# A change to a kernel

A Trainium2 kernel in raw Bass. Each change is traced through the code before it is run; then its result is given, and at the end why.

## The inputs

From the reference program:

~~~python
kernel_name = 'mk_macaron_d1_jaxref_r4_257eb4'
_drawn_inputs = setup_inputs
def setup_inputs(seed: int=0):
    np.random.seed(seed)
    _w = jnp.asarray
    def _L0_attn_setup():
        import jax, jax.numpy as jnp
        import numpy as np
        MASK_VAL = -1000000000.0
        D_MODEL = 256
        N_HEADS = 16
        key = jax.random.key(seed)
        ks = jax.random.split(key, 7)
        b, n, d = (2, 512, D_MODEL)
        def xavier(k, shape):
            fan_in, fan_out = (shape[1], shape[0])
            lim = float(np.sqrt(6.0 / (fan_in + fan_out)))
            return jax.random.uniform(k, shape, jnp.float32, -lim, lim)
        return {'x': jax.random.normal(ks[0], (b, n, d), jnp.float32), 'Wq': xavier(ks[1], (d, d)), 'bq': jnp.zeros((d,), jnp.float32), 'Wkv': xavier(ks[2], (2 * d, d)), 'bkv': jnp.zeros((2 * d,), jnp.float32), 'Wo': xavier(ks[3], (d, d)), 'bo': jnp.zeros((d,), jnp.float32)}
    _L0_attn_in = _L0_attn_setup()
    def _L0_ffn_setup():
        import jax, jax.numpy as jnp
        import numpy as np
        CAPACITY_FACTOR = 1.25
        key = jax.random.key(seed)
        ks = jax.random.split(key, 6)
        B, S, H, E = (4, 1024, 256, 8)
        scale = 1.0 / np.sqrt(H)
        return {'tokens': jax.random.normal(ks[0], (B, S, H), dtype=jnp.float32), 'gate_w': jax.random.normal(ks[1], (E, H), dtype=jnp.float32) * scale, 'w1': jax.random.normal(ks[2], (E, H, H), dtype=jnp.float32) * scale, 'b1': jax.random.normal(ks[3], (E, H), dtype=jnp.float32) * 0.01, 'w2': jax.random.normal(ks[4], (E, H, H), dtype=jnp.float32) * scale, 'b2': jax.random.normal(ks[5], (E, H), dtype=jnp.float32) * 0.01}
    _L0_ffn_in = _L0_ffn_setup()
    _d = {'L0_attn_x': _L0_attn_in['x'], 'L0_attn_Wq': _L0_attn_in['Wq'], 'L0_attn_bq': _L0_attn_in['bq'], 'L0_attn_Wkv': _L0_attn_in['Wkv'], 'L0_attn_bkv': _L0_attn_in['bkv'], 'L0_attn_Wo': _L0_attn_in['Wo'], 'L0_attn_bo': _L0_attn_in['bo'], 'L0_ffn_gate_w': _L0_ffn_in['gate_w'], 'L0_ffn_w1': _L0_ffn_in['w1'], 'L0_ffn_b1': _L0_ffn_in['b1'], 'L0_ffn_w2': _L0_ffn_in['w2'], 'L0_ffn_b2': _L0_ffn_in['b2']}
    _x0 = _d['L0_attn_x']
    _d['L0_attn_x'] = jax.random.normal(jax.random.fold_in(jax.random.key(seed), 1), (8, 1024, 256), dtype=_x0.dtype)
    del _x0
    return _d
def setup_inputs(seed=0):
    import zlib
    import numpy as np
    out = dict(_drawn_inputs(seed))
    spreads = {'L0_attn_bq': (0.0, 0.8), 'L0_attn_bkv': (0.0, 0.1), 'L0_attn_bo': (0.0, 0.1)}
    factors = {}
    for name, (base, spread) in spreads.items():
        noise = np.random.default_rng([zlib.crc32(name.encode()), seed]).standard_normal(out[name].shape)
        drawn = base * np.exp(spread * noise) if base else spread * noise
        out[name] = jnp.asarray(drawn.astype(out[name].dtype))
    for name, factor in factors.items():
        out[name] = (out[name] * factor).astype(out[name].dtype)
    return out
~~~

## The kernel

This version passes the check below. Parts that the changes do not touch are left out, as marked.

~~~python
import concourse.bass as bass
from concourse import mybir
from collections import namedtuple
from contextlib import ExitStack
FP32 = mybir.dt.float32
BF16 = mybir.dt.bfloat16
INT32 = mybir.dt.int32
ALU = mybir.AluOpType
ACT = mybir.ActivationFunctionType
AX = mybir.AxisListType
B, S, D = 8, 1024, 256
H, HD = 16, 16
HG, NG = 4, 4
P = 128
TB = S // P
NT = B * TB
DC = D // P
CW = 512
CT = CW // P
NCH = B * S // CW
TOP2_EARLY = (B - 1) * TB - CT
LOADS = 4
E = 8
CAP = int(1.25 * B * S / E)
EPS = 1e-5
KROWS = 6 * HD
MPARTS = 3
MROWS = MPARTS * HG
VW = HD + 1
BIG = 3.0e38
NU = 48
TOP2_OPS = 12
NGRP = NU // HG
RUNS = ((0, 3, 0), (3, 2, 1), (5, 1, 2))
STACK_DMAS = len(RUNS) + sum(times for _, times, _ in RUNS)
PLACE = {
    "v": (5, 9, 18, 21), "otr3": (1, 12), "qk3": (15, 24), "x_norm": (8, 24), "xt": (27, 30, 38, 44),
    "bo": (8, 20, 28, 36), "ont": (1, 10, 20, 30), "wo": (7, 16, 25, 36), "otr0": (13, 33), "qk0": (4, 23),
# ... lines 39 to 48 stand in the diff
MFIN_PARTS = (4, 5)
OEV_AT = 0
EARLY = 15
def group_shape(g):
    if g < CT:
        return 0, g, g * P, True
    jb = g - CT
    return 1, jb, max(0, jb - CT) * P, jb >= CT
def score_banks():
    place, n = {}, 0
    for g in range(NGRP):
        width = CW - group_shape(g)[2]
        share = CW // width
        for h in range(HG):
            place[g, h] = (n + h // share, h % share, share, width)
        n += HG // share
    return place, n
SCORE_BANKS, NSB = score_banks()
def exps_through(g):
    return SCORE_BANKS[g, HG - 1][0] + 1
def exps_before(i):
    return i - 2 if i >= 3 else max(j for j in range(NSB) if j % 3 == i) + 1 - NSB
def max_units():
    full = [(ib, h, 0, CW, False) for ib in range(CT, TB) for h in range(HG)]
    diag = [(ib, h, ib // CT * CW, (ib % CT + 1) * P, True) for ib in range(TB) for h in range(HG)]
    out = diag[:len(full)]
    for f, d in zip(full, diag[len(full):]):
# ... lines 76 to 78 left out
HALF_UNITS = (CT * HG, NU)
def step_plan(hg, prev, nxt, spec):
    extra = {}
    def put(u, *events):
        extra.setdefault(u, []).extend(events)
# ... lines 84 to 88 left out
    def project():
        hq = (hg + NG - 1) % NG
        for c, u in enumerate(PLACE[f"qk{hq}"]):
            put(u, ("use", "qk", hq, c))
            put(u + Q2_LAG, ("q2", hq, c))
            put(u + Q3_LAG, ("q3", hq, c))
    def heads_out():
        hq = (hg + NG - 1) % NG
        for c, u in enumerate(PLACE[f"otr{hq}"]):
            put(u, ("use", "otr", hq, c))
    def gate_jobs(c):
        norm, *units = PLACE[f"gate{c}"]
        norm_jobs("last", c, norm)
        for u, job in zip(units, (("xg", c, 0), ("xg", c, 1), ("lg", c), ("lt", c, "last"))):
            put(u, ("use",) + job)
    if hg > 0 or prev:
        heads_out()
    if prev if hg == 0 else nxt:
        project()
    if hg == 0:
        if prev:
            for j, u in enumerate(PLACE["v"]):
                put(u, ("use", "v", j))
        if nxt:
            for c, u in enumerate(PLACE["x_norm"]):
                norm_jobs("next", c, u)
            for i, u in enumerate(PLACE["xt"]):
                put(u, ("use", "xt", i // 2, i % 2))
    if hg == 1:
        for i, u in enumerate(PLACE["bo"]):
            put(u, ("bo", i))
        if prev:
            for j in range(4):
                put(PLACE["ont"][j], ("use", "ont", j))
                put(PLACE["wo"][j], ("use", "wo", j, "last"))
            put(PLACE["wo"][-1] + 2, ("out",))
    if hg >= 2 and prev:
        gate_jobs(hg - 2)
    if hg >= 2 and nxt and spec:
        for u, what in zip(PLACE["before"][hg - 2], ("lg0", "lt0")):
            put(u, ("use", what, hg - 2))
    if hg == 1 and spec:
        put(PLACE["xload"], ("xload",))
    if not nxt and spec:
        if hg == 1:
            for k in range(TOP2_OPS):
                put(PLACE["top0"][0] + PLACE["top0"][1] * k, ("top0", k))
        if hg == 2:
            put(PLACE["count0"], ("count0",))
            put(PLACE["total0"], ("use", "total0"))
    if hg == NG - 1 and not nxt:
        for u, job in zip(PLACE["end"], (("otr", 3, 0), ("ont", 0), ("wo", 0, "this"), ("ont", 1),
                                                 ("wo", 1, "this"))):
            put(u, ("use",) + job)
        put(PLACE["end"][-1] + 2, ("outs", 0))
        norm_jobs("this", 0, NU - 1 - NORM_LAG - NORM_STEP * (CT - 1))
        put(PLACE["top2"], ("top2",))
    if hg < NG - 1 or nxt:
        for c in range(2):
            for k in range(MFIN_PARTS[c]):
                put(HALF_UNITS[c] - EARLY + k, ("mfin", c, k))
            put(PLACE["mtr"][hg][c], ("use", "mtr", c))
    plan = []
    for g in range(NGRP):
        for h in range(HG):
            plan.append(("st", g, h))
            if h == 0 and not (hg == 0 and not prev and g < 2):
                plan.append(("pv", (g - 2) % NGRP))
            if h == OEV_AT and g in (1, CT + 1) and not (hg == 0 and not prev and g == 1):
                plan.append(("oev", int(g == 1)))
            u = HG * g + h + EARLY
            ahead = 1 + u // NU
            if hg + ahead < NG or nxt:
                plan.append(("s", ahead, u % NU))
            plan += extra.get(HG * g + h, [])
    return [(hg,) + e for e in plan]
def batch_plan(prev, nxt, spec):
    return [e for hg in range(NG) for e in step_plan(hg, prev, nxt, spec)]
def prologue_plan(spec):
    def project(hq, c):
        return [(3, "use", "qk", hq, c), (3, "q2", hq, c), (3, "q3", hq, c)]
    def norm(c):
        return ([(3, "lnstat", "next", c, t) for t in range(CT)] + [(3, "lnaggr", "next", c)]
                + [(3, "lnnorm", "next", c, t) for t in range(CT)])
# ... lines 173 to 183 stand in the diff
                plan += [(3, "mfin", c, k) for k in range(MFIN_PARTS[c])]
# ... lines 185 to 193 stand in the diff
        return (0, "use") + a
    def side(*a):
        return (0, "side") + a
    def pair(j):
        tiles = (2 * j, 2 * j + 1)
        return ([(0, "lnstat", "pair", 1, t) for t in tiles] + [(0, "lnaggr", "pair", j)]
                + [(0, "lnnorm", "pair", 1, t) for t in tiles])
    plan = [(0, "pv", NGRP - 2), (0, "pv", NGRP - 1), (0, "oev", 1), use("otr", 3, 1), side(0, "xg", 0), use("ont", 2),
            side(1, "xg", 1), use("wo", 2, "last"), (0, "outs", 1), side(2, "lg"), use("ont", 3), side(3, "lt"),
            use("wo", 3, "last"), (0, "outs", 2)]
    return (plan + pair(0) + [use("xg", 1, 0)] + pair(1) + [(0, "top2b",)]
# ... lines 205 to 211 stand in the diff
    return sum(e[1] == kind for e in plan)
def make_sections(spec):
    before = {"use": 0, "lnaggr": 0, "lnnorm": 0}
    out = []
    for plan, times, b in ((prologue_plan(spec), 1, -1), (batch_plan(False, True, spec), 1, 0),
                           (batch_plan(True, True, spec), B - 2, 1), (batch_plan(True, False, spec), 1, B - 1),
                           (epilogue_plan(), 1, B)):
        out.append((plan, times, b, dict(before)))
        for k in before:
            before[k] += times * count(plan, k)
    return out, before
PLANS = [make_sections(spec) for spec in (False, True)]
def walk(sig, handle):
    for plan, times, b0, start in PLANS[sig.spec][0]:
        for i in range(times):
            seen = {k: start[k] + i * count(plan, k) for k in start}
            for hg, kind, *a in plan:
                def n(k, more=0):
                    return seen[k] + more
# ... lines 231 to 233 left out
def wait(eng, sem, value):
    if not isinstance(value, int) or value > 0:
        eng.wait_ge(sem, value)
def program(nc, x, wqk_t, wv_t, wo_t, bqk, bv, bo, gate_t, w1_t, b1, w2_t, b2, out):
    with ExitStack() as ctx:
# ... lines 239 to 241 left out
        def pb(name):
            return ctx.enter_context(nc.psum_tensor(name, [P, CW], FP32))
        def sem(name):
            return ctx.enter_context(nc.semaphore(name))
        x_all = sb("x_all", [P, NT, D])
        w_qk = sb("w_qk", [P, DC, NG, P])
        w_v = sb("w_v", [P, DC, D])
        w_o = sb("w_o", [P, DC, D])
        w_gate = sb("w_gate", [P, DC, 32])
        qk_bias = sb("qk_bias", [P, NG])
        qk_scale = sb("qk_scale", [P, 1])
        v_bias = sb("v_bias", [P, DC])
        bo_row = sb("bo_row", [P, 1, D])
        ident = sb("ident", [P, P])
        ident16 = sb("ident16", [P, P], BF16)
        causal = sb("causal", [P, CW], BF16)
# ... lines 258 to 261 left out
        xn = sb("xn", [P, CT, D])
        x_t = sb("x_t", [P, DC, S])
        xg_t = sb("xg_t", [P, DC, CW])
        qk32 = sb("qk32", [P, CW])
        parts = sb("parts", [P, 2, 3, CW], BF16)
        q_stack = sb("q_stack", [P, NG, HG, S], BF16)
        k_stack = sb("k_stack", [P, NG, HG, S], BF16)
        v_aug = sb("v_aug", [P, TB, H, VW])
        probs = sb("probs", [P, 2, HG, CW])
        o_raw = sb("o_raw", [P, S])
        sum_inv = sb("sum_inv", [P, CT * HG, 1])
        o_tok = sb("o_tok", [P, TB, D])
        o_t = sb("o_t", [P, DC, 2 * P])
        max_diag = sb("max_diag", [P, 2, HG, TB])
        max_full = sb("max_full", [P, 2, HG, CT])
        max_rest = sb("max_rest", [P, HG, CT])
        max_parts = sb("max_parts", [P, MPARTS, HG, TB], BF16)
        row_of_head = sb("row_of_head", [32, HG, 1], BF16)
        lg_t = sb("lg_t", [P, P])
        logits = [sb(f"logits{layer}", [P, NT, E]) for layer in range(2)]
# ... lines 282 to 290 left out
        tables = (gate_tables([probs[:, 0, i, :] for i in range(3)], probs[:, 0, 3, :]),
                  gate_tables([x_t[:, 0, 0:CW], x_t[:, 0, CW:S], x_t[:, 1, 0:CW]], x_t[:, 1, CW:S]))
        moe_space = q_stack[:, :, :, :].rearrange("p g h s -> p (g h s)").bitcast(FP32)
        w1_e = moe_space[:, 0:512].rearrange("p (c f) -> p c f", c=DC)
        w2_e = moe_space[:, 512:1024].rearrange("p (c f) -> p c f", c=DC)
        b2_e = moe_space[:, 1024:1280].rearrange("p (t f) -> p t f", t=1)
        b1_e = moe_space[:, 1280:1282]
        hidden = moe_space[:, 2048:3072].rearrange("p (c t) -> p c t", c=DC)
        hidden_e = moe_space[:, 3072:4096].rearrange("p (c t) -> p c t", c=DC)
        y_e = moe_space[:, 4096:5120].rearrange("p (t f) -> p t f", t=CT)
        st_bank = [pb(f"st{i}") for i in range(3)]
        s_bank = [pb(f"s{i}") for i in range(3)]
# ... lines 303 to 308 stand in the diff
        gate_weight_in = sem("gate_weight_in")
        bias_scaled = sem("bias_scaled")
        consts_ready = sem("consts_ready")
        consts_step = sem("consts_step")
        x_in = [sem(f"x_in{i}") for i in range(LOADS)]
        max_rows_ready = sem("max_rows_ready")
        first, again = (Walk(spec, [sem(f"parts_out{i}_{run}") for i in range(2)],
                             [sem(f"stack_in{i}_{run}") for i in range(NG)],
                             *(sem(f"{name}_{run}") for name in WALK_SEMS))
                        for run, spec in (("first", True), ("again", False)))
# ... lines 319 to 330 left out
        STACK_IN = 16 * STACK_DMAS
# ... lines 332 to 337 left out
        def x_tiles(t0, n):
            return x_all[:, bass.ds(t0, n), :]
        def row_out(t, width):
            return misc[:, t * width:(t + 1) * width]
        def vector_stats(t, tile):
            nc.vector.bn_stats(stats[:, t, :], x_tiles(tile, 1)[:, 0, :])
        def vector_aggregate(eng, tiles=range(CT)):
# ... lines 345 to 348 left out
        def vector_normalise(t, tile, dst=xn):
            return nc.vector.tensor_scalar(dst[:, t, :], x_tiles(tile, 1)[:, 0, :], mean_var[:, t, 0:1],
                                           rstd[:, t:t + 1], ALU.subtract, ALU.mult)
        def pool_rstd(eng, fenced, value, t0=0, t1=CT):
            nc.gpsimd.tensor_scalar_add(rstd[:, t0:t1], mean_var[:, t0:t1, 1], EPS).then_inc(fenced, 1)
            eng.wait_ge(fenced, value)
            return nc.gpsimd.tensor_tensor(rstd[:, t0:t1], rstd[:, t0:t1], neg_half[:, t0:t1], ALU.pow)
        moe_rstd_sum = [sem(f"moe_rstd_sum{i}") for i in range(2)]
        def tensor_gate_logits(bank, xt):
            for dc in range(DC):
                for t in range(CT):
                    last = nc.tensor.matmul(bank[32 * t:32 * t + 32, 0:P], w_gate[:, dc, :],
                                            xt[:, dc, t * P:(t + 1) * P], start=dc == 0, stop=dc == DC - 1)
            return last
        def tensor_transpose_tiles(dst, src, t0):
            for dc in range(DC):
                for t in range(2):
                    i = 2 * dc + t
                    last = nc.tensor.transpose(dst[:, i * P:(i + 1) * P],
                                               src[:, t0 + t, dc * P:(dc + 1) * P], ident[:, :])
            return last
        def pair_view(bank):
            return bank[:, :].rearrange("p (c t) -> p c t", c=DC)
        def logits_view(bank):
            return bank[:, 0:P].rearrange("p (t e) -> p t e", t=CT)[:, :, 0:E]
# ... lines 374 to 393 left out
        def run(eng, attention, moe, idle, ready):
            attention(first)
# ... lines 396 to 403 left out
        def _(eng):
            def load_x(chunk, landed):
                eng.dma_start(x_tiles(chunk * CT, CT), x[chunk * CT:(chunk + 1) * CT, :, :].rearrange("t p d -> p t d"))\
                   .then_inc(landed, 16)
            for k in range(LOADS):
                load_x(k, x_in[k])
            def moe_sync(layer):
                def expert(c, e):
                    eng.wait_ge(baton[layer], moe_value(c, e, 0))
                    passed(eng, "sync")
                    for dst, src in ((w1_e, w1_t[bass.ds(e, 1), :, :].rearrange("e (c p) f -> p (e c) f", p=P)),
                                     (w2_e, w2_t[bass.ds(e, 1), :, :].rearrange("e (c p) f -> p (e c) f", p=P)),
                                     (b1_e, b1[bass.ds(e, 1), :].rearrange("e (c p) -> p (e c)", p=P)),
                                     (b2_e, b2[bass.ds(e, 1), :].partition_broadcast(P))):
                        eng.dma_start(dst, src).then_inc(moe_weights_in[layer], 16)
                moe_experts(eng, layer, None, None, expert)
            def handle(sig, b, n, hg, kind, *a):
                if kind == "q3":
                    hq, c = a
                    m = (4, hq if hg == 0 else hq + NG)
                    eng.wait_ge(sig.part3_ready, lin(b, 2 * m[0], 2 * m[1] + c + 1))
                    if c == 0:
                        wait(eng, sig.stack_in[hq], lin(b, STACK_IN, 0 if hg == 0 else STACK_IN))
# ... lines 427 to 433 stand in the diff
                        for r, times, part in RUNS:
                            rows = slice(r * HD, (r + times) * HD)
                            eng.dma_start(q_stack[rows, hq, :, :].rearrange("r h c -> r (h c)"),
                                          part_dram[hq, 0, 0:times, :, :].rearrange("k (d h) c -> (k d) (h c)", h=HG))\
                               .then_inc(sig.stack_in[hq], 16)
                            for copy in range(times):
                                rows = slice((r + copy) * HD, (r + copy + 1) * HD)
                                eng.dma_start(k_stack[rows, hq, :, :].rearrange("r h c -> r (h c)"),
                                              part_dram[hq, 1, part, :, :].rearrange("(d h) c -> d (h c)", h=HG))\
                                   .then_inc(sig.stack_in[hq], 16)
# ... lines 444 to 448 left out
                elif kind == "outs":
                    t0, tiles = ((0, CT), (CT, 2), (CT + 2, 2))[a[0]]
                    eng.wait_ge(sig.misc_free, n("use", 1))
                    eng.dma_start(out[(B - 1) * TB + t0:(B - 1) * TB + t0 + tiles, :, :].rearrange("t p d -> p t d"),
                                  x_tiles((B - 1) * TB + t0, tiles)).then_inc(sig.out_written, 16)
                elif kind == "out":
                    eng.wait_ge(sig.misc_free, n("use", 1))
                    eng.dma_start(out[bass.ds(b * TB - TB, TB), :, :].rearrange("t p d -> p t d"),
                                  x_tiles(b * TB - TB, TB)).then_inc(sig.out_written, 16)
            def attention(sig):
                walk(sig, handle)
                eng.wait_ge(sig.out_written, 16 * (B + 2))
# ... lines 461 to 472 left out
        def _(eng):
            nc.gpsimd.memset(ident[:, :], 0.0)
# ... lines 475 to 480 left out
            nc.gpsimd.affine_select(out=ident[:, :], in_=ident[:, :], compare_op=ALU.not_equal, fill=1.0,
                                    base=0, pattern=[[-1, P]], channel_multiplier=1)
            nc.gpsimd.affine_select(out=causal[:, CW - P:CW], in_=causal[:, CW - P:CW], compare_op=ALU.is_ge,
                                    fill=-BIG, base=0, pattern=[[-1, P]], channel_multiplier=1)
            nc.gpsimd.memset(qk_scale[0:HG * HD, :], HD ** -0.5)
            for e in range(E):
                nc.gpsimd.memset(rank[:, 0, e:e + 1], float(E - e))
            nc.gpsimd.memset(v_aug[:, :, :, HD:VW], 1.0).then_inc(consts_step, 1)
            eng.wait_ge(consts_step, 2)
            for k in range(MPARTS):
                nc.gpsimd.affine_select(out=row_of_head[:, :, :], in_=row_of_head[:, :, :],
                                        compare_op=ALU.not_equal, fill=-1.0, base=-HG * k,
                                        pattern=[[-1, HG], [0, 1]], channel_multiplier=1).then_inc(max_rows_ready, 1)
                eng.wait_ge(max_rows_ready, k + 1)
            nc.gpsimd.tensor_copy(ident16[:, :], ident[:, :]).then_inc(consts_ready, 1)
# ... lines 496 to 501 left out
            def handle(sig, b, n, hg, kind, *a):
                if kind == "st":
                    g, h = a
                    if h == HG - 1 and group_shape(g)[3]:
                        eng.wait_ge(sig.exp_done, lin(b, NSB * NG, NSB * hg + exps_through(g)))
                        now = probs[:, g % 2, :, 0:P]
                        nc.gpsimd.affine_select(out=now, in_=now, compare_op=ALU.is_ge, fill=0.0, base=0,
                                                pattern=[[0, HG], [1, P]], channel_multiplier=-1)\
                            .then_inc(sig.sel_done, 1)
                elif kind == "lnaggr":
                    eng.wait_ge(sig.stats_ready, n("lnaggr", 1))
                    part = (2 * a[1], 2 * a[1] + 2) if a[0] == "pair" else (0, CT)
                    pool_rstd(eng, sig.rstd_sum, n("lnaggr", 1), *part).then_inc(sig.rstd_ready, 1)
                elif kind == "use" and a[0] == "qk":
                    hq, c = a[1:]
                    m = hq if hg == 0 else hq + NG
                    wait(eng, sig.part3_ready, lin(b, 2 * NG, 2 * m + c))
                    eng.wait_ge(sig.misc_free, n("use", 2))
                    nc.gpsimd.tensor_tensor(qk32[:, :], qk32[:, :], parts[:, c, 0, :], ALU.subtract)\
                        .then_inc(sig.rest_ready, 1)
                elif kind == "q3":
                    hq, c = a
                    m = hq if hg == 0 else hq + NG
# ... lines 525 to 527 left out
                elif kind == "bo":
                    eng.wait_ge(sig.xn_ready, n("lnnorm"))
                    now = x_tiles(b * TB + 2 * a[0], 2)
                    nc.gpsimd.tensor_tensor(now, now, bo_row[:, :, :].to_broadcast([P, 2, D]), ALU.add)\
                        .then_inc(sig.bo_added, 1)
            def attention(sig):
                nc.gpsimd.sem_inc(sig.misc_free, 1)
# ... lines 535 to 540 left out
        def _(eng):
            for dst, src in ((w_qk[:, :, :, :], wqk_t.rearrange("(c p) g f -> p c g f", p=P)),
                             (qk_bias[:, :], bqk.rearrange("g p -> p g")),
# ... lines 544 to 547 left out
                eng.dma_start(dst, src).then_inc(weights_in, 16)
            eng.dma_start(w_gate[:, :, 0:E], gate_t.rearrange("(c p) e -> p c e", p=P)).then_inc(gate_weight_in, 16)
            def moe_scalar(layer):
# ... lines 551 to 554 left out
                def chunk(c, turn):
                    eng.wait_ge(baton[layer], turn(4))
                    for dc in range(DC):
                        last = nc.scalar.activation(xg_t[:, dc, :], st_bank[dc][:, :], ACT.Copy)
                    last.then_inc(baton[layer], 1)
                def expert(c, e):
                    eng.wait_ge(baton[layer], moe_value(c, e, 1))
                    for fc in range(DC):
                        nc.scalar.activation(hidden[:, fc, :], st_bank[fc][:, :], ACT.Identity,
                                             bias=b1_e[:, fc:fc + 1])
                    eng.drain()
                    nc.scalar.activation(hidden_e, hidden, ACT.Exp, scale=-1.0).then_inc(baton[layer], 1)
                moe_experts(eng, layer, gate, chunk, expert)
            def evict(sig, b, n, hg, what, *a):
# ... lines 569 to 578 stand in the diff
                    m = hq if hg == 0 else hq + NG
# ... lines 580 to 614 stand in the diff
                if kind == "st":
                    g, h = a
                    i, part, share, width = SCORE_BANKS[g, h]
                    if h == 0:
                        wait(eng, sig.pv_done, lin(b, NGRP * NG, NGRP * hg + g - 1))
                    if part == share - 1:
                        eng.wait_ge(sig.st_full, lin(b, NSB * NG, NSB * hg + i + 1))
                        nc.scalar.activation(probs[:, g % 2, h - part:h + 1, 0:width],
                                             st_bank[i % 3][:, 0:share * width]
                                             .rearrange("p (h c) -> p h c", c=width), ACT.Exp)\
                            .then_inc(sig.exp_done, 1)
                elif kind == "oev":
                    c = a[0]
                    eng.wait_ge(sig.pv_done, lin(b, NGRP * NG, NGRP * hg + (CT, 0)[c]))
                    nc.scalar.activation(o_raw[:, c * CW:(c + 1) * CW], o_bank[:, :], ACT.Copy).then_inc(sig.o_out, 1)
                elif kind == "use":
                    evict(sig, b, n, hg, *a)
                elif kind == "side":
                    k, what, *j = a
                    eng.wait_ge(sig.side_full, k + 1)
                    if what == "xg":
                        taken = nc.scalar.activation(xg_t[:, :, 2 * j[0] * P:2 * (j[0] + 1) * P], pair_view(side_bank),
                                                     ACT.Copy)
                    elif what == "lg":
                        taken = nc.scalar.activation(lg_t[:, :], side_bank[:, 0:P], ACT.Copy)
                    else:
                        taken = nc.scalar.activation(logits[1][:, (B - 1) * TB:(B - 1) * TB + CT, :], logits_view(side_bank),
                                                     ACT.Copy)
                    taken.then_inc(sig.side_free, 1)
# ... lines 644 to 650 left out
        def _(eng):
            for bank in st_bank + s_bank + [o_bank, misc]:
                nc.vector.memset(bank[:, :], 0.0)
            eng.drain().then_inc(consts_ready, 1)
            def top2_op(given, table, t0, t1, k):
                vec = nc.vector
                chosen, work, left, top, best = (part[:, t0:t1, :] for part in table)
                wide = lambda ap: ap.to_broadcast([P, t1 - t0, E])
                given = given[:, t0:t1, :]
# ... lines 660 to 675 left out
            def top2(layer, t0, t1):
# ... lines 677 to 682 left out
            def decide(layer, taken):
                vec = nc.vector
                vec.tensor_scalar(kept[:, 0, :], misc[:, 0:E], float(CAP), None, ALU.is_le).then_inc(taken, 1)
# ... lines 686 to 740 left out
            def handle(sig, b, n, hg, kind, *a):
                if kind == "s":
                    ahead, u = a
                    ib, h, j0, width, diag = MAX_UNITS[u]
                    eng.wait_ge(sig.s_full, lin(b, NU * NG, NU * (hg + ahead) + u + 1))
                    bank = s_bank[u % 3][:, 0:width]
                    if diag:
                        nc.vector.tensor_tensor_reduce(out=bank, in0=bank, in1=causal[:, CW - width:CW],
                                                       scale=1.0, scalar=-BIG, op0=ALU.add, op1=ALU.max,
                                                       accum_out=max_diag[:, (hg + ahead) % 2, h, ib:ib + 1]).then_inc(sig.max_done, 1)
                    else:
                        nc.vector.tensor_reduce(max_full[:, (hg + ahead) % 2, h, ib - CT:ib - CT + 1], bank, AX.X, ALU.max)\
                            .then_inc(sig.max_done, 1)
                elif kind == "mfin":
                    c, k = a
                    step, tiles = (hg + 1) % 2, slice(a[0] * CT, (a[0] + 1) * CT)
                    mx, part = max_diag[:, step, :, tiles], [max_parts[:, i, :, tiles] for i in range(MPARTS)]
# ... lines 758 to 766 left out
                    else:
                        nc.vector.tensor_tensor(part[2], max_rest[:, :, :], part[1], ALU.subtract)\
                            .then_inc(sig.mparts_ready, 1)
                elif kind in ("lnstat", "lnnorm"):
# ... lines 771 to 779 left out
                    else:
                        if t == 0 and what == "pair":
                            eng.wait_ge(sig.rstd_ready, n("lnaggr"))
                            eng.wait_ge(sig.side_full, 2)
# ... lines 784 to 791 left out
                elif kind == "top2b":
                    eng.wait_ge(sig.side_free, 4)
# ... lines 794 to 804 left out
                elif kind == "ones":
                    if sig.spec:
                        hq = a[0]
                        eng.wait_ge(max_rows_ready, MPARTS)
                        rows = nc.vector.tensor_copy(k_stack[KROWS:P, hq, :, :],
                                                     row_of_head[:, :, :].to_broadcast([32, HG, S]))
                        if hq == NG - 1:
                            rows.then_inc(max_rows_ready, 1)
# ... lines 813 to 821 left out
                elif kind == "top2":
                    eng.wait_ge(sig.misc_free, n("use", 1))
                    top2(1, 0, TOP2_EARLY)
                elif kind == "q2":
                    hq, c = a
# ... lines 827 to 829 left out
                elif kind == "use" and a[0] == "otr":
                    hq, c = a[1:]
                    eng.wait_ge(sig.misc_full, n("use", 1))
                    heads = misc[:, :].rearrange("p (q w) -> p q w", w=32)
                    nc.vector.reciprocal(sum_inv[:, :, :], heads[:, :, HD:VW])
                    eng.drain()
                    nc.vector.tensor_tensor(
                        o_tok[:, c * CT:(c + 1) * CT, hq * HG * HD:(hq + 1) * HG * HD]
                        .rearrange("p t (h d) -> p t h d", h=HG),
                        heads[:, :, 0:HD].rearrange("p (t h) d -> p t h d", t=CT),
                        sum_inv[:, :, :].to_broadcast([P, CT * HG, HD])
                        .rearrange("p (t h) d -> p t h d", t=CT), ALU.mult).then_inc(sig.misc_free, 1)
                elif kind == "use" and a[0] == "wo":
                    j, what = a[1:]
                    eng.wait_ge(sig.misc_full, n("use", 1))
                    eng.wait_ge(sig.bo_added, lin(b, 4, j + 1 + BATCH[what] * 4))
                    now = x_tiles(b * TB + (2 * j + BATCH[what] * TB), 2)
                    nc.vector.tensor_tensor(now, misc[:, :].rearrange("p (t d) -> p t d", t=2), now, ALU.add)\
                        .then_inc(sig.misc_free, 1)
# ... lines 849 to 855 left out
            def attention(sig):
                walk(sig, handle)
                eng.wait_ge(sig.misc_free, PLANS[sig.spec][1]["use"] + 1)
# ... lines 859 to 869 left out
        def _(eng):
            eng.wait_ge(consts_ready, CONSTS)
            def moe_tensor(layer):
                def chunk(c, turn):
                    eng.wait_ge(baton[layer], turn(3))
                    for t in range(CT):
                        for dc in range(DC):
                            last = nc.tensor.transpose(st_bank[dc][:, t * P:(t + 1) * P],
                                                       xn[:, t, dc * P:(dc + 1) * P], ident[:, :])
                    last.then_inc(baton[layer], 1)
                def expert(c, e):
                    eng.wait_ge(baton[layer], moe_value(c, e, 0))
                    eng.wait_ge(moe_weights_in[layer], c * (64 * E) + e * 64 + 64)
                    for fc in range(DC):
                        for dc in range(DC):
                            last = nc.tensor.matmul(st_bank[fc][:, :], w1_e[:, dc, fc * P:(fc + 1) * P],
                                                    xg_t[:, dc, :], start=dc == 0, stop=dc == DC - 1)
                    last.then_inc(baton[layer], 1)
                    eng.wait_ge(baton[layer], moe_value(c, e, 3))
                    for t in range(CT):
                        for fc in range(DC):
                            last = nc.tensor.matmul(s_bank[t // 2][:, t % 2 * D:(t % 2 + 1) * D],
                                                    hidden[:, fc, t * P:(t + 1) * P], w2_e[:, fc, :],
                                                    start=fc == 0, stop=fc == DC - 1)
                    last.then_inc(baton[layer], 1)
                moe_experts(eng, layer, None, chunk, expert)
# ... lines 896 to 947 stand in the diff
            def handle(sig, b, n, hg, kind, *a):
                if kind == "st":
                    g, h = a
                    qc, jb, off, _ = group_shape(g)
                    u = HG * g + h
# ... lines 953 to 958 stand in the diff
                        wait(eng, sig.exp_done, lin(b, NSB * NG, NSB * hg + exps_before(i)))
                    score = nc.tensor.matmul(st_bank[i % 3][:, part * width:(part + 1) * width],
                                     k_stack[0:KROWS + MROWS, hg, h, jb * P:(jb + 1) * P],
                                     q_stack[0:KROWS + MROWS, hg, h, qc * CW + off:(qc + 1) * CW],
                                     start=True, stop=True)
                    if part == share - 1:
                        score.then_inc(sig.st_full, 1)
                elif kind == "s":
# ... lines 967 to 973 stand in the diff
                                     k_stack[0:KROWS, hm, h, j0:j0 + width], start=True, stop=True)\
                        .then_inc(sig.s_full, 1)
                elif kind == "pv":
                    g = a[0]
                    back = g >= NGRP - 2
                    of = hg - back
                    _, jb, off, diag = group_shape(g)
                    if g == 0:
                        wait(eng, sig.o_out, lin(b, 2 * NG, 2 * hg))
                    if g == CT:
                        eng.wait_ge(sig.o_out, lin(b, 2 * NG, 2 * hg + 1))
                    if hg == 0 and not back and jb % 2 == 0 and diag:
                        eng.wait_ge(sig.misc_free, v_taken[jb // 2])
# ... lines 987 to 990 left out
                    for h in range(HG):
                        last = nc.tensor.matmul(o_bank[32 * h:32 * h + VW, off:CW],
                                                v_aug[:, jb, of % NG * HG + h, :],
                                                probs[:, g % 2, h, 0:CW - off], start=g in (0, CT),
# ... lines 995 to 998 left out
                elif kind == "side":
                    k, what, *j = a
                    wait(eng, sig.side_free, k)
                    if what == "xg":
                        if k == 0:
                            eng.wait_ge(sig.xn_ready, n("lnnorm"))
                        last = tensor_transpose_tiles(side_bank, xn, 2 * j[0])
                    elif what == "lg":
                        last = tensor_gate_logits(side_bank, xg_t)
                    else:
                        last = nc.tensor.transpose(side_bank[:, 0:P], lg_t[:, :], ident[:, :])
                    last.then_inc(sig.side_full, 1)
# ... lines 1011 to 1017 left out
_OUT_SHAPE = (NT, P, D)
def kernel(L0_attn_x, L0_attn_Wq, L0_attn_bq, L0_attn_Wkv, L0_attn_bkv, L0_attn_Wo, L0_attn_bo,
# ... lines 1020 to 1023 left out
    def grouped(q, k):
        parts = [p.reshape(p.shape[:-1] + (NG, HG, HD)).swapaxes(-1, -2).reshape(p.shape[:-1] + (NG, HG * HD))
# ... lines 1026 to 1028 left out
    wk, wv = a["L0_attn_Wkv"][:D], a["L0_attn_Wkv"][D:]
    arrays = {
# ... lines 1031 to 1034 left out
        "bqk": grouped(a["L0_attn_bq"], a["L0_attn_bkv"][:D]),
# ... lines 1036 to 1052 left out
~~~

## The check

Each version is built for the chip and then run in the instruction-level simulator with its race detector on. The run must end, and the outputs must be finite and agree with the reference within bounds. A version can fail by a data race, a semaphore race, a deadlock, NaN or inf, wrong values, a read of memory that it has not written, or a refusal by the build. The simulator fills memory that was never written with NaN and refuses most reads of bytes that still belong to an earlier tile.

## Change 1, to the kernel above

~~~diff
--- before.py
+++ after.py
@@ -39,10 +39,9 @@
     "otr1": (0, 9), "qk1": (5, 26), "gate0": (4, 19, 23, 31, 36),
     "otr2": (1, 9), "qk2": (5, 22), "gate1": (4, 18, 26, 31, 37),
     "end": (24, 26, 29, 32, 35), "top2": 17, "before": ((12, 17), (12, 28)), "xload": 0, "top0": (2, 4), "count0": 2,
-    "total0": 7,
+    "total0": 7, "pro_v": (1, 3), "pro_qk": (8, 17, 28, 37, 46, 55), "pro_before": (5, 12),
     "mtr": ((33, 40), (39, 42), (14, 40), (14, 42)),
 }
-PROLOGUE_FIRST, PROLOGUE_STEP = 2, 9
 NORM_STEP = 1
 NORM_LAG = 9
 Q2_LAG, Q3_LAG = 3, 5
@@ -173,11 +172,15 @@
     def turn(c):
         return [(3, "use", "xt", c, j) for j in range(2)]
     plan = norm(0) + turn(0) + norm(1) + [(3, "weights",)] + project(0, 0) + turn(1) + project(0, 1)
-    plan += [(3, "use", "v", j) for j in range(2)] + project(1, 0) + [(3, "use", "v", j) for j in range(2, 4)]
-    plan += project(1, 1) + [(3, "ones", hq) for hq in range(NG)]
+    plan += [(3, "ones", hq) for hq in range(NG)] + [(3, "use", "v", j) for j in range(2)]
+    jobs = {u: [(3, "use", "v", j)] for j, u in zip((2, 3), PLACE["pro_v"])}
+    for i, u in enumerate(PLACE["pro_qk"]):
+        for job, at in zip(project(1 + i // 2, i % 2), (u, u + 7, u + 9)):
+            jobs.setdefault(at, []).append(job)
     if spec:
-        plan += [(3, "use", what, c) for c in range(2) for what in ("lg0", "lt0")]
-    halves = [(hq, c) for hq in range(2, NG) for c in range(2)]
+        for c, u in enumerate(PLACE["pro_before"]):
+            jobs.setdefault(u, []).append((3, "use", "lg0", c))
+            jobs.setdefault(u + 2, []).append((3, "use", "lt0", c))
     for u in range(NU + EARLY):
         for c in range(2):
             if u == HALF_UNITS[c]:
@@ -185,9 +188,7 @@
             if u == HALF_UNITS[c] + 6:
                 plan.append((3, "use", "mtr", c))
         plan.append((3, "s", 1 + u // NU, u % NU))
-        for i, half in enumerate(halves):
-            first = PROLOGUE_FIRST + i * PROLOGUE_STEP
-            plan += [job for job, at in zip(project(*half), (first, first + 7, first + 9)) if at == u]
+        plan += jobs.get(u, [])
     return plan
 def epilogue_plan():
     def use(*a):
@@ -205,7 +206,8 @@
             + [use("xg", 1, 1), use("lg", 1), use("lt", 1, "last")])
 WALK_SEMS = ("misc_full", "misc_free", "stats_ready", "rstd_ready", "rstd_sum", "xn_ready", "rest_ready",
              "part2_ready", "part3_ready", "st_full", "exp_done", "sel_done", "pv_done", "o_out", "s_full",
-             "max_done", "mparts_ready", "bo_added", "out_written", "side_full", "side_free")
+             "max_done", "mparts_ready", "bo_added", "out_written", "side_full", "side_free",
+             "first_half_in")
 Walk = namedtuple("Walk", ("spec", "parts_out", "stack_in") + WALK_SEMS)
 BATCH = {"last": -1, "pair": -1, "this": 0, "next": 1}
 def count(plan, kind):
@@ -303,6 +305,9 @@
         o_bank = pb("o_bank")
         misc = pb("misc")
         side_bank = s_bank[0]
+        prologue_ring = (misc, *st_bank)
+        def use_bank(b, n):
+            return misc if b >= 0 else prologue_ring[n("use") % len(prologue_ring)]
         misc16 = misc[:, :].bitcast(BF16)
         part_dram = nc.dram_tensor("part_dram", [NG, 2, 3, HG * HD, S], BF16, kind="Internal").ap()
         weights_in = sem("weights_in")
@@ -427,7 +432,20 @@
                     for qk in range(2):
                         eng.dma_start(part_dram[hq, qk, :, :, c * CW:(c + 1) * CW].rearrange("k p c -> p k c"),
                                       parts[qk * HG * HD:(qk + 1) * HG * HD, c, :, :]).then_inc(sig.parts_out[c], 16)
-                    if c == 1:
+                    if b < 0 and hq == 0:
+                        eng.wait_ge(sig.parts_out[c], 32)
+                        landed, cols = (sig.first_half_in, sig.stack_in[0])[c], slice(c * CW, (c + 1) * CW)
+                        for r, times, part in RUNS:
+                            rows = slice(r * HD, (r + times) * HD)
+                            eng.dma_start(q_stack[rows, hq, :, cols],
+                                          part_dram[hq, 0, 0:times, :, cols].rearrange("k (d h) c -> (k d) h c", h=HG))\
+                               .then_inc(landed, 16)
+                            for copy in range(times):
+                                rows = slice((r + copy) * HD, (r + copy + 1) * HD)
+                                eng.dma_start(k_stack[rows, hq, :, cols],
+                                              part_dram[hq, 1, part, :, cols].rearrange("(d h) c -> d h c", h=HG))\
+                                   .then_inc(landed, 16)
+                    elif c == 1:
                         for half in range(2):
                             eng.wait_ge(sig.parts_out[half], lin(b, 32 * m[0], 32 * m[1] + 32))
                         wait(eng, sig.pv_done, lin(b, NGRP * m[0], NGRP * (m[1] - 3)))
@@ -569,10 +587,11 @@
                 if what in ("otr", "wo", "total0"):
                     return
                 eng.wait_ge(sig.misc_full, n("use", 1))
+                bank = use_bank(b, n)
                 if what == "v":
                     j = a[0]
                     nc.scalar.activation(v_aug[:, 2 * j:2 * j + 2, :, 0:HD],
-                                         misc[:, :].rearrange("p (t h d) -> p t h d", t=2, d=HD), ACT.Copy)\
+                                         bank[:, :].rearrange("p (t h d) -> p t h d", t=2, d=HD), ACT.Copy)\
                         .then_inc(sig.misc_free, 1)
                 elif what == "qk":
                     hq, c = a
@@ -580,35 +599,35 @@
                     wait(eng, sig.parts_out[c], lin(b, 32 * NG, 32 * m))
                     wait(eng, sig.part3_ready, lin(b, 2 * NG, 2 * m + c))
                     for dst in (qk32[:, :], parts[:, c, 0, :]):
-                        last = nc.scalar.activation(dst, misc[:, :], ACT.Identity, bias=qk_bias[:, hq:hq + 1],
+                        last = nc.scalar.activation(dst, bank[:, :], ACT.Identity, bias=qk_bias[:, hq:hq + 1],
                                                     scale=qk_scale[:, :])
                     last.then_inc(sig.misc_free, 1)
                 elif what == "xt":
                     c, j = a
                     t0 = c * CW + 2 * j * P
-                    nc.scalar.activation(x_t[:, :, t0:t0 + 2 * P], pair_view(misc), ACT.Copy).then_inc(sig.misc_free, 1)
+                    nc.scalar.activation(x_t[:, :, t0:t0 + 2 * P], pair_view(bank), ACT.Copy).then_inc(sig.misc_free, 1)
                 elif what == "xg":
                     j = a[1]
-                    nc.scalar.activation(xg_t[:, :, 2 * j * P:2 * (j + 1) * P], pair_view(misc), ACT.Copy)\
+                    nc.scalar.activation(xg_t[:, :, 2 * j * P:2 * (j + 1) * P], pair_view(bank), ACT.Copy)\
                         .then_inc(sig.misc_free, 1)
                 elif what in ("lg", "lg0"):
-                    nc.scalar.activation(lg_t[:, :], misc[:, 0:P], ACT.Copy).then_inc(sig.misc_free, 1)
+                    nc.scalar.activation(lg_t[:, :], bank[:, 0:P], ACT.Copy).then_inc(sig.misc_free, 1)
                 elif what == "lt":
                     nc.scalar.activation(logits[1][:, bass.ds(b * TB + (a[0] * CT + BATCH[a[1]] * TB), CT), :],
-                                         logits_view(misc), ACT.Copy).then_inc(sig.misc_free, 1)
+                                         logits_view(bank), ACT.Copy).then_inc(sig.misc_free, 1)
                 elif what == "lt0":
-                    nc.scalar.activation(logits[0][:, bass.ds(b * TB + (a[0] * CT + TB), CT), :], logits_view(misc),
+                    nc.scalar.activation(logits[0][:, bass.ds(b * TB + (a[0] * CT + TB), CT), :], logits_view(bank),
                                          ACT.Copy).then_inc(sig.misc_free, 1)
                 elif what == "ont":
                     for dc in range(DC):
-                        last = nc.scalar.activation(o_t[:, dc, :], misc[:, dc * 2 * P:(dc + 1) * 2 * P],
+                        last = nc.scalar.activation(o_t[:, dc, :], bank[:, dc * 2 * P:(dc + 1) * 2 * P],
                                                     ACT.Identity, bias=v_bias[:, dc:dc + 1])
                     last.then_inc(sig.misc_free, 1)
                 elif what == "mtr":
                     c, hm = a[0], (hg + 1) % NG
                     rows = slice(KROWS, KROWS + MROWS)
                     nc.scalar.activation(q_stack[rows, hm, :, c * CW:(c + 1) * CW],
-                                         misc[rows, :].rearrange("p (o c) -> p o c", o=1)
+                                         bank[rows, :].rearrange("p (o c) -> p o c", o=1)
                                          .to_broadcast([MROWS, HG, CW]), ACT.Copy)\
                         .then_inc(sig.misc_free, 1)
             def handle(sig, b, n, hg, kind, *a):
@@ -896,52 +915,60 @@
             def total_counts():
                 return nc.tensor.matmul(misc[:, 0:E], v_aug[:, 0, 0, HD:VW].to_broadcast([P, P]), counts[:, :],
                                         start=True, stop=True)
-            v_taken = {}
+            v_taken, xt_taken = {}, {}
             def fill(sig, b, n, hg, what, *a):
-                wait(eng, sig.misc_free, n("use", 1))
+                bank = use_bank(b, n)
+                if b >= 0 or what == "lt0":
+                    eng.wait_ge(sig.misc_free, n("use", 1))
+                else:
+                    wait(eng, sig.misc_free, n("use", 1) + 1 - len(prologue_ring))
+                    if what in ("qk", "v", "lg0"):
+                        eng.wait_ge(sig.misc_free, xt_taken[a[0] // 2 if what == "v" else a[-1]])
+                    elif what == "xt":
+                        xt_taken[a[0]] = n("use", 2)
                 if what == "v":
                     v_taken[a[0]] = n("use", 2)
                     for t in range(2):
                         for dc in range(DC):
                             t0 = (2 * a[0] + t) * P
-                            last = nc.tensor.matmul(misc[:, t * D:(t + 1) * D], x_t[:, dc, t0:t0 + P],
+                            last = nc.tensor.matmul(bank[:, t * D:(t + 1) * D], x_t[:, dc, t0:t0 + P],
                                                     w_v[:, dc, :], start=dc == 0, stop=dc == DC - 1)
                 elif what == "qk":
                     hq, c = a
                     for dc in range(DC):
-                        last = nc.tensor.matmul(misc[:, :], w_qk[:, dc, hq, :], x_t[:, dc, c * CW:(c + 1) * CW],
+                        last = nc.tensor.matmul(bank[:, :], w_qk[:, dc, hq, :], x_t[:, dc, c * CW:(c + 1) * CW],
                                                 start=dc == 0, stop=dc == DC - 1)
                 elif what in ("xt", "xg"):
                     eng.wait_ge(sig.xn_ready, n("lnnorm"))
-                    last = tensor_transpose_tiles(misc, xn, 2 * a[1])
+                    last = tensor_transpose_tiles(bank, xn, 2 * a[1])
                 elif what == "lg":
-                    last = tensor_gate_logits(misc, xg_t)
+                    last = tensor_gate_logits(bank, xg_t)
                 elif what == "lg0":
-                    last = tensor_gate_logits(misc, x_t[:, :, a[0] * CW:(a[0] + 1) * CW])
+                    last = tensor_gate_logits(bank, x_t[:, :, a[0] * CW:(a[0] + 1) * CW])
                 elif what == "total0":
                     eng.wait_ge(counted, 1)
                     last = total_counts()
                 elif what in ("lt", "lt0"):
-                    last = nc.tensor.transpose(misc[:, 0:P], lg_t[:, :], ident[:, :])
+                    last = nc.tensor.transpose(bank[:, 0:P], lg_t[:, :], ident[:, :])
                 elif what == "otr":
                     hq, c = a
                     own = hq == hg
                     eng.wait_ge(sig.o_out, lin(b, 2 * NG, 2 * (hg + own) + c - 1))
                     for t in range(CT):
                         t0 = c * CW + t * P
-                        last = nc.tensor.transpose(misc[:, t * P:(t + 1) * P], o_raw[:, t0:t0 + P], ident[:, :])
+                        last = nc.tensor.transpose(bank[:, t * P:(t + 1) * P], o_raw[:, t0:t0 + P], ident[:, :])
                 elif what == "ont":
-                    last = tensor_transpose_tiles(misc, o_tok, 2 * a[0])
+                    last = tensor_transpose_tiles(bank, o_tok, 2 * a[0])
                 elif what == "wo":
                     for t in range(2):
                         for dc in range(DC):
-                            last = nc.tensor.matmul(misc[:, t * D:(t + 1) * D], o_t[:, dc, t * P:(t + 1) * P],
+                            last = nc.tensor.matmul(bank[:, t * D:(t + 1) * D], o_t[:, dc, t * P:(t + 1) * P],
                                                     w_o[:, dc, :], start=dc == 0, stop=dc == DC - 1)
                 elif what == "mtr":
                     c = a[0]
                     eng.wait_ge(sig.mparts_ready, lin(b, 2 * NG, 2 * (hg + 1) + c + 1))
                     for t in range(CT):
-                        last = nc.tensor.matmul(misc[KROWS:KROWS + MROWS, t * P:(t + 1) * P],
+                        last = nc.tensor.matmul(bank[KROWS:KROWS + MROWS, t * P:(t + 1) * P],
                                                 max_parts[:, :, :, :].rearrange("p k h t -> p (k h) t")[:, :, c * CT + t],
                                                 ident16[:, :], start=True, stop=True)
                 last.then_inc(sig.misc_full, 1)
@@ -953,6 +980,7 @@
                     if u == 0:
                         if b == 0 and hg == 0:
                             eng.wait_ge(max_rows_ready, MPARTS + 1)
+                            eng.wait_ge(sig.misc_free, n("use", 1))
                         eng.wait_ge(sig.stack_in[hg], lin(b, STACK_IN, STACK_IN))
                     i, part, share, width = SCORE_BANKS[g, h]
                     if part == 0:
@@ -967,7 +995,9 @@
                     ahead, u = a
                     hm = (hg + ahead) % NG
                     ib, h, j0, width, _ = MAX_UNITS[u]
-                    if u == 0:
+                    if u == 0 and b < 0 and ahead == 1:
+                        eng.wait_ge(sig.first_half_in, STACK_IN)
+                    elif u == (HALF_UNITS[0] if b < 0 and ahead == 1 else 0):
                         eng.wait_ge(sig.stack_in[hm], lin(b, STACK_IN, STACK_IN * (1 + (hg + ahead) // NG)))
                     wait(eng, sig.max_done, lin(b, NU * NG, NU * (hg + ahead) + u - 2))
                     nc.tensor.matmul(s_bank[u % 3][:, 0:width], q_stack[0:KROWS, hm, h, ib * P:(ib + 1) * P],
~~~

### Trace

1. The diff, hunk by hunk.
 - `PLACE` gains `"pro_v": (1, 3)`, `"pro_qk": (8, 17, 28, 37, 46, 55)` and `"pro_before": (5, 12)`. `PROLOGUE_FIRST` and `PROLOGUE_STEP` go.
 - `prologue_plan` now places v(2), v(3), the projections of hq 1 to 3 and lg0/lt0 through a `jobs` dict keyed by unit. "ones" moves earlier.
 - The unit loop emits `jobs.get(u, [])`.
 - `WALK_SEMS` gains `first_half_in`.
 - `use_bank` rotates prologue uses over misc and st0 to st2.
 - Sync's q3 for hq 0 in the prologue sends each half on its own, to `first_half_in` or `stack_in[0]`.
 - `evict` and `fill` use `bank`. `fill` gets looser prologue waits plus `xt_taken`.
 - The first "st" waits for all prologue evictions. The prologue "s" waits split between `first_half_in` and `stack_in[0]`.

2. Ring waits. Is a bank refilled before its eviction? Use n goes to bank n % 4. The wait is `n("use", 1) + 1 - len(prologue_ring)` = n - 2. `misc_free` starts at 1 through `nc.gpsimd.sem_inc(sig.misc_free, 1)`, and each eviction adds 1 in Scalar queue order. A value of n - 2 therefore means that uses 0 to n - 4 are evicted.
 - n = 0 and n = 2: the value is at most 0, so no wait is issued, and these banks are fresh.
 - n = 4: value 2, so use 0 on misc is evicted.
 The same-bank predecessor is always covered. Neighbouring uses sit on different banks, so there is no collision between a Tensor write and a Scalar read.

3. Reads of `x_t`. The old wait covered every earlier eviction. Now `xt_taken[c] = n("use", 2)` is set last at j = 1, and `misc_free` at that value means that both evictions of chunk c are done. For qk, `a[-1]` is c. For v, `a[0] // 2` maps j 0 and 1 to chunk 0 and j 2 and 3 to chunk 1. For lg0, `a[-1]` is c. lt0 keeps the full wait, so `lg_t` is written first. These close.

4. Handing st banks over to batch 0. The first event of batch 0 is ("st", 0, 0), with u = 0, b = 0 and hg = 0. It adds `eng.wait_ge(sig.misc_free, n("use", 1))`, which means all prologue uses are evicted. Uses with b >= 0 return to misc under the full wait.

5. Half stacks for hq 0. `STACK_DMAS` = 3 + (3 + 2 + 1) = 9. Each half issues 3 q DMAs and 6 k DMAs, all to one semaphore, so each reaches 144 = `STACK_IN`. The wait `sig.parts_out[c]` ≥ 32 covers both DRAM writes of that half. `MAX_UNITS` begins with 16 diagonal units of ib 0 to 3, with j0 = 0 and width at most 512, so units 0 to 15 read columns 0 to 511 only. Unit 16 = `HALF_UNITS[0]` waits for `stack_in[0]`. For ahead = 2, unit 0 waits for `stack_in[1]`. No gap appears here.

6. Does the loop emit every job? The bound is `for u in range(NU + EARLY)` with NU = 48 and EARLY = 15, so u runs from 0 to 62. The projections use `zip(project(1 + i // 2, i % 2), (u, u + 7, u + 9))`:
 - i = 0, hq 1, c 0: units 8, 15, 17.
 - i = 1, hq 1, c 1: units 17, 24, 26.
 - i = 2, hq 2, c 0: units 28, 35, 37.
 - i = 3, hq 2, c 1: units 37, 44, 46.
 - i = 4, hq 3, c 0: units 46, 53, 55.
 - i = 5, hq 3, c 1: units 55, 62, 64.
 The "use" at 55 and the "q2" at 62 are emitted. The "q3" of (3, 1) is stored under key 64. The loop ends at 62, and `return plan` follows with no flush of what remains. That q3 is absent from the plan of every engine. The removed code placed its last q3 at 2 + 27 + 9 = 38, well inside the loop.

7. What does that q3 supply?
 - On GpSimd, "q3" has its body in lines 525 to 527, left out. On Sync, each "q3" waits for `part3_ready` at one more than the previous one, so each GpSimd q3 accounts for one count. The prologue should leave `part3_ready` at 8 (hq 0 to 3, two halves); it now leaves 7.
 - On Sync, q3 with c = 1 is the event that issues all stack DMAs for hq > 0, under `elif c == 1:`. `stack_in[3]` therefore stays at 0.

8. Could a later event supply the missing count? In batch 0, hg = 0 has prev False, so no projection is planned there. At hg = 1, `project()` uses hq = 0, with its "use" at unit 4. Scalar's qk evict does `wait(eng, sig.part3_ready, lin(b, 2 * NG, 2 * m + c))` with m = 0 + 4 and c = 0. That is 8, if `lin` (its definition is left out) is b times the first number plus the second; the prologue targets agree, since b = -1 and m = hq + 4 give 2·hq + c. The semaphore stands at 7. The next increment is the q3 of this same projection, which needs this eviction. GpSimd's qk step waits for the same value. Scalar stalls in queue order, so no further exponentials run and the "st" matmuls stop on `exp_done`.

9. Is there a second blockage that does not rest on `lin` for part3? In batch 0 at hg = 1, "s" with ahead 2 reaches hm = 3 at unit 33 and waits for `stack_in[3]` at `STACK_IN`. The only DMAs to `stack_in[3]` come from a q3 of hq 3 with c = 1, and the next such projection is in batch 1 at hg = 0. Tensor would wait there without end even if Scalar had passed.

10. Does anything fail before this? With c = 0 of hq 3, q3 at 55 is emitted and only sends its parts to DRAM. hq 1 and hq 2 are complete by units 26 and 46, before their readers at ahead 2 and in batch 0. Batch 0 at hg = 0 reads stacks 0, 1 and 2 only, all of them landed. No data race appears in the printed lines before the stall.

11. Weighing. The ring, the `xt_taken` waits and the half stacks close. The dropped q3 at unit 64 is certain on every schedule: one `part3_ready` count and all `stack_in[3]` DMAs never come, and Scalar, GpSimd and Tensor wait without end in batch 0 at hg = 1. The forecast is a deadlock.

Verdict before the run: it deadlocks (chance of passing: 3 in 100).

### Result

The version deadlocked.

~~~text
DeadlockException: Deadlock detected!
simulate(): machine quiescent with 23 timeline(s) still parked — deadlock:
  core 0 I-11675: parked on SemWait { wait: SyncWait { sync_type: semaphore, id: 122, ant_name: Some("rest_ready_first"), wait_mode: sem_ge_imm, wait_value: Some(9), wait_reg: None }, receive_overhead_ns: 7 }
  core 0 I-122: parked on SemWait { wait: SyncWait { sync_type: semaphore, id: 124, ant_name: Some("part3_ready_first"), wait_mode: sem_ge_imm, wait_value: Some(9), wait_reg: None }, receive_overhead_ns: 0 }
  core 0 I-1565: parked on SemWait { wait: SyncWait { sync_type: semaphore, id: 124, ant_name: Some("part3_ready_first"), wait_mode: sem_ge_imm, wait_value: Some(8), wait_reg: None }, receive_overhead_ns: 8 }
[cut]
~~~

## Trying a fix

Steps 6 to 8 found this fault: `part3_ready_first` waits for 8 where the prologue leaves 7. The `part3_ready_first` and `rest_ready_first` waits for 9 are downstream; the message is cut. Emitting leftover jobs after the loop restores q3, its count and stack DMAs without moving another event.

~~~diff
--- before.py
+++ after.py
@@ -190,4 +190,7 @@
         plan.append((3, "s", 1 + u // NU, u % NU))
         plan += jobs.get(u, [])
+    for u in sorted(jobs):
+        if u >= NU + EARLY:
+            plan += jobs[u]
     return plan
 def epilogue_plan():
~~~

Only key 64 lies past the loop, so exactly one q3 is appended, after its q2 at 62. `part3_ready` then reaches 8 and `stack_in[3]` reaches 144 before batch 0 needs them. No use is added, so the ring and the `misc_free` counts stay as traced. The remaining risk is a fault in the ring or the half stacks that the early stall hid; their printed waits all close. Chance of passing: 88 in 100.

The patched version passed the check.

The pass confirms that the job left over at key 64 was what stopped the run; the patched version was not run on a chip. The patch cures the fault and keeps the whole change. The last q3 simply follows the jobs of unit 62, the last unit of the prologue. A longer loop with its "s" event guarded would emit it too. That the `rest_ready_first` wait is downstream rests on Vector's q2, whose lines are left out.

## Why change 1 failed

The deciding rule comes from the code: a job keyed past the bound of the loop that fetches it is dropped silently, and every engine walks the same plan, so no engine supplies what it owed. Before the change the last start plus the largest lag stayed well inside the loop. A chip would hang too, as waits on semaphores that nothing raises cannot be met; not run there.

The trace in hindsight. The forecast was right. Step 6 decided it, by listing all six projections against the loop's last unit; steps 7 and 8 carried it to the semaphore counts, and these three hold. Step 8 assumed the unseen definition of `lin`; the printed waits for 8 and 9 bear that reading out. Step 7 inferred GpSimd's `part3_ready` increment from Sync's targets, its lines being left out. Step 9's second blockage, on `stack_in[3]`, has the same dropped event as its cause, and the patched version does not have it. The ring, `xt_taken` and half-stack arguments of steps 2 to 5 stand in lines the patch leaves alone, and the patched version passed.

To carry over. When a schedule files jobs under unit numbers plus lags and a bounded loop fetches them, add the largest lag to the last start and compare it with the loop's last value. A job past it vanishes along with its semaphore increments.
